# A change to a kernel

A Trainium2 kernel in raw Bass. Each change is traced through the code before it is run; then its result is given, and at the end why.

## The inputs

From the reference program:

~~~python
kernel_name = 'mk_prb_d1_jaxref_r8_15db8b'
_drawn_inputs = setup_inputs
def setup_inputs(seed: int=0):
    np.random.seed(seed)
    _w = jnp.asarray
    def _L0_attn_setup():
        import jax, jax.numpy as jnp
        import numpy as np
        B, S, D, H = (4, 256, 128, 16)
        DK = D // H
        def apply_rope(x, pos, inv_freq):
            sincos = pos[:, :, None].astype(jnp.float32) * inv_freq
            sin = jnp.repeat(jnp.sin(sincos), 2, axis=-1)[:, None]
            cos = jnp.repeat(jnp.cos(sincos), 2, axis=-1)[:, None]
            x_rot = jnp.stack([-x[..., 1::2], x[..., ::2]], axis=-1).reshape(x.shape)
            return x * cos + x_rot * sin
        key = jax.random.key(seed)
        ks = jax.random.split(key, 5)
        scale = 1.0 / np.sqrt(D)
        x = jax.random.normal(ks[0], (B, S, D), dtype=jnp.float32)
        W_q = jax.random.normal(ks[1], (D, D), dtype=jnp.float32) * scale
        W_k = jax.random.normal(ks[2], (D, D), dtype=jnp.float32) * scale
        W_v = jax.random.normal(ks[3], (D, D), dtype=jnp.float32) * scale
        W_o = jax.random.normal(ks[4], (D, D), dtype=jnp.float32) * scale
        return {'x': x, 'W_q': W_q, 'W_k': W_k, 'W_v': W_v, 'W_o': W_o}
    _L0_attn_in = _L0_attn_setup()
    def _L0_ffn_setup():
        import jax, jax.numpy as jnp
        import numpy as np
        E, K, D, F = (8, 2, 128, 512)
        EPS = 1e-06
        B, S = (2, 128)
        key = jax.random.key(seed)
        ks = jax.random.split(key, 6)
        s_in = 1.0 / np.sqrt(D)
        s_mid = 1.0 / np.sqrt(F)
        return {'x': jax.random.normal(ks[0], (B, S, D), dtype=jnp.float32), 'Wg': jax.random.normal(ks[1], (D, E), dtype=jnp.float32) * s_in, 'gamma': jnp.ones((E, D), dtype=jnp.float32), 'beta': jnp.zeros((E, D), dtype=jnp.float32), 'W1': jax.random.normal(ks[2], (E, D, F), dtype=jnp.float32) * s_in, 'b1': jnp.zeros((E, F), dtype=jnp.float32), 'W2': jax.random.normal(ks[3], (E, F, D), dtype=jnp.float32) * s_mid, 'b2': jnp.zeros((E, D), dtype=jnp.float32)}
    _L0_ffn_in = _L0_ffn_setup()
    _d = {'L0_attn_x': _L0_attn_in['x'], 'L0_attn_W_q': _L0_attn_in['W_q'], 'L0_attn_W_k': _L0_attn_in['W_k'], 'L0_attn_W_v': _L0_attn_in['W_v'], 'L0_attn_W_o': _L0_attn_in['W_o'], 'L0_ffn_Wg': _L0_ffn_in['Wg'], 'L0_ffn_gamma': _L0_ffn_in['gamma'], 'L0_ffn_beta': _L0_ffn_in['beta'], 'L0_ffn_W1': _L0_ffn_in['W1'], 'L0_ffn_b1': _L0_ffn_in['b1'], 'L0_ffn_W2': _L0_ffn_in['W2'], 'L0_ffn_b2': _L0_ffn_in['b2']}
    _x0 = _d['L0_attn_x']
    _d['L0_attn_x'] = jax.random.normal(jax.random.fold_in(jax.random.key(seed), 1), (4, 1024, 128), dtype=_x0.dtype)
    del _x0
    return _d
def setup_inputs(seed=0):
    import zlib
    import numpy as np
    out = dict(_drawn_inputs(seed))
    spreads = {'L0_ffn_gamma': (1.0, 0.2),
     'L0_ffn_beta': (0.0, 0.316),
     'L0_ffn_b1': (0.0, 0.319),
     'L0_ffn_b2': (0.0, 0.1)}
    factors = {}
    for name, (base, spread) in spreads.items():
        noise = np.random.default_rng([zlib.crc32(name.encode()), seed]).standard_normal(out[name].shape)
        drawn = base * np.exp(spread * noise) if base else spread * noise
        out[name] = jnp.asarray(drawn.astype(out[name].dtype))
    for name, factor in factors.items():
        out[name] = (out[name] * factor).astype(out[name].dtype)
    return out
~~~

## The kernel

This version passes the check below. Parts that the changes do not touch are left out, as marked.

~~~python
import math
from contextlib import ExitStack
import numpy as np
import concourse.bass as bass
from concourse import mybir
F32 = mybir.dt.float32
BF16 = mybir.dt.bfloat16
I32 = mybir.dt.int32
U32 = mybir.dt.uint32
ALU = mybir.AluOpType
ACT = mybir.ActivationFunctionType
AX = mybir.AxisListType
P = 128
B, S, D = 4, 1024, 128
H, DK = 16, 8
E, F = 8, 512
T = B * S // P
TB = S // P
CH = 512
PAIRS = B * H // 2
PB = PAIRS // B
PARTS = 3
ROWS = PARTS * PARTS * DK
KR = ROWS + PARTS
LOADS = 2 * PARTS * PARTS
KB = S // P
FC = F // P
SLOT_TILES = 72
BODY = 6
W_LEN = F + F + FC + 2 + D
W2_AT, B1_AT, GA_AT, BE_AT, B2_AT = F, 2 * F, 2 * F + FC, 2 * F + FC + 1, 2 * F + FC + 2
SCALE = 1.0 / math.sqrt(DK)
SAFE = 60.0
MID = 8
ITERS = PAIRS // 2
def build(nc, x_d, wq_d, wk_d, wv_d, wo_d, wg_d, gamma_d, beta_d, w1_d, b1_d, w2_d, b2_d, cos_d, sin_d, const_d,
          out_d):
    ctx = ExitStack()
    with ctx:
        def sb(name, shape, dt=F32):
            return ctx.enter_context(nc.sbuf_tensor(name, shape, dt))
        def sem(name):
            return ctx.enter_context(nc.semaphore(name))
        parts_d = [nc.dram_tensor(f"parts_{s}", [PARTS, PAIRS, 2 * DK, S], BF16, kind="Internal").ap()
                   for s in "qk"]
        xs_d = nc.dram_tensor("slot_in", [(SLOT_TILES + 1) * P, D], F32, kind="Internal").ap()
        ys_d = nc.dram_tensor("slot_out", [SLOT_TILES * P, D], F32, kind="Internal").ap()
# ... lines 48 to 53 left out
        ring = sb("ring", [P, 8, CH])
        prod_c = [ring[:, k, :] for k in range(4)]
        prod_s = [ring[:, 4 + k, :] for k in range(4)]
        probs = [ring[:, 2 * k:2 * k + 2, :] for k in range(4)]
        work = sb("work", [P, 3 * PARTS * CH // 2])
        part = work[:, :].bitcast(BF16).rearrange("p (k i c) -> p k i c", k=3, i=PARTS)
        cos = sb("cos", [P, S])
        sin = sb("sin", [P, S])
        const = sb("const", [P, 4 * P])
        ident, before = const[:, 0:P], const[:, P:2 * P]
        same_head = const[:, 2 * P:3 * P]
        iota_e, iota_t = const[:, 3 * P:3 * P + E], const[:, 3 * P + E:3 * P + E + SLOT_TILES + 1]
        ones = sb("ones", [P, P])
        wr = sb("wr", [P, 4, D])
        wT = sb("wT", [P, 4, D])
        wvg = sb("wvg", [P, D + E])
        woT = sb("woT", [P, D])
        rows = sb("rows", [P, D])
        w_all = sb("w_all", [P, E, W_LEN])
        w_tile = [sb(f"w_tile{k}", [P, W_LEN]) for k in range(3)]
        qs = [sb(f"qs{k}", [P, 2, S], BF16) for k in range(2)]
        ks = [sb(f"ks{k}", [P, 2, S], BF16) for k in range(2)]
        v_aug = [sb(f"v_aug{k}", [P, KB, 2, 32]) for k in range(2)]
        acc_s = sb("acc_s", [P, CH])
        rec = sb("rec", [P, 4, 4])
        stats = sb("stats", [P, T, 6])
# ... lines 80 to 87 left out
        exp_s = sb("exp_s", [P, 4, E])
        exp_i = sb("exp_i", [P, 2, E], I32)
        slot_f = sb("slot_f", [P, 2, T])
        slot = sb("slot", [P, 2, T], U32)
        owner_f = sb("owner_f", [1, 2, SLOT_TILES + 1])
        owner = sb("owner", [1, SLOT_TILES + 1], I32)
        peak = sb("peak", [P, 2, 2 * B])
        peak2 = sb("peak2", [P, 4, B])
        flag_f = sb("flag_f", [1, 2, 1])
        flag = sb("flag", [1, 1], I32)
        tiles = [work[:, k * P:(k + 1) * P] for k in range(3 * PARTS * CH // 2 // P)]
        xt, xsT, ys, oT, fin = tiles[0:3], tiles[3:5], tiles[5:7], tiles[7:9], tiles[0:4]
        hT = [work[:, (9 + FC * k) * P:(9 + FC * (k + 1)) * P].rearrange("p (c n) -> p c n", c=FC) for k in range(2)]
        mx = sb("mx", [P, 2 * TB])
        mrow = wr[0:2 * TB, 0:3, :]
        mpart = sb("mpart", [2 * TB, PARTS, P], BF16)
        sc = [ctx.enter_context(nc.psum_tensor(f"sc{k}", [P, 2 * CH], F32)) for k in range(3)]
        acc = [ctx.enter_context(nc.psum_tensor(f"acc{k}", [P, CH], F32)) for k in range(2)]
        x_in = [sem(f"x_in{b}") for b in range(B)]
        w_in, rows_in, const_in, rope_in, gate_in, exp_in = (
            sem(n) for n in ("w_in", "rows_in", "const_in", "rope_in", "gate_in", "exp_in"))
# ... lines 109 to 112 left out
        xtr, xtr_out, proj, rope_out, v_mm, v_out = (sem(n) for n in
                                                     ("xtr", "xtr_out", "proj", "rope_out", "v_mm", "v_out"))
        rope_sum, hi_ok, mid_in, mid_ok, lo_ok = (sem(n) for n in
                                                            ("rope_sum", "hi_ok", "mid_in", "mid_ok", "lo_ok"))
        part_out = [sem(f"part_out{k}") for k in range(3)]
        gap_ok, gate_exp, pick_ok, rank_mm, slot_ok, owner_ok = (sem(n) for n in
                                                                 ("gap_ok", "gate_exp", "pick_ok", "rank_mm",
                                                                  "slot_ok", "owner_ok"))
        bound_in, bound_mm, bound_ok, bound_tr, flag_ok = (sem(n) for n in
                                                           ("bound_in", "bound_mm", "bound_ok", "bound_tr",
                                                            "flag_ok"))
        base_ok = sem("base_ok")
        qk_in = [sem(f"qk_in{k}") for k in range(2)]
        v_ok, s_mm, e_ok, pv_mm, acc_ok, acc_tr, norm_ok = (sem(n) for n in
                                                                   ("v_ok", "s_mm", "e_ok", "pv_mm",
                                                                    "acc_ok", "acc_tr", "norm_ok"))
        m_mm, m_red, m_tr, m_split, m_in, m_chain, m_seen, rec_ok = (sem(n) for n in
# ... lines 130 to 138 left out
        block = ctx.enter_context(nc.Block())
        def wait(eng, s, value):
            if not isinstance(value, int) or value > 0:
                eng.wait_ge(s, value)
        def steps():
            return [(4 * b + 2 * c + s, b, c, s) for b in range(B) for c in range(2) for s in range(2)]
        def token_tile(batch, half, c):
            return batch * TB + half * (TB // 2) + c
        @block.sync
        def _(sp):
            for b in range(B):
                sp.dma_start(x[:, b * TB:(b + 1) * TB, :],
                             x_d[b].rearrange("(t p) d -> p t d", p=P)).then_inc(x_in[b], 16)
            sp.dma_start(cos[:, :], cos_d).then_inc(rope_in, 16)
            sp.dma_start(sin[:, :], sin_d).then_inc(rope_in, 16)
            for e in range(E):
                sp.dma_start(w_all[:, e, 0:F], w1_d[e]).then_inc(exp_in, 16)
                sp.dma_start(w_all[:, e, W2_AT:W2_AT + F].rearrange("p (c d) -> p c d", c=FC),
                             w2_d[e].rearrange("(c p) d -> p c d", p=P)).then_inc(exp_in, 16)
                sp.dma_start(w_all[:, e, B2_AT:B2_AT + D], b2_d[e:e + 1, :].to_broadcast([P, D])).then_inc(exp_in, 16)
            for n, b, c, s in steps():
                sp.wait_ge(lo_ok, n + 1)
                for i in range(PARTS):
                    dst = parts_d[s][i, b * PB:(b + 1) * PB, :, c * CH:(c + 1) * CH]
                    sp.dma_start(dst.rearrange("a r t -> (a r) t"), part[:, n % 3, i, :]).then_inc(part_out[n % 3], 16)
            def load_pair(p, k):
                wait(sp, s_mm, 16 * (p - 1))
                for side, dst in ((0, qs[k]), (1, ks[k])):
                    for i in range(PARTS):
                        for j in range(PARTS):
                            r = (PARTS * i + j) * DK
                            src = parts_d[side][(i, j)[side], bass.ds(p, 1), :, :]
                            src = src.rearrange("o (a d) t -> (o d) a t", a=2)
                            sp.dma_start(dst[r:r + DK, :, :], src).then_inc(qk_in[k], 16)
            for k in range(3):
                sp.wait_ge(part_out[k], 16 * PARTS * len(steps()[k::3]))
            sp.wait_ge(stack_ok, 1)
            load_pair(0, 0)
            load_pair(1, 1)
# ... lines 178 to 180 left out
            def tile_io(i, j):
                t = BODY * i + j
                wait(sp, xt_tr, t)
                sp.dma_start(xt[(j + 2) % 3], xs_d[bass.ds((t + 2) * P, P), :]).then_inc(xt_in[(j + 2) % 3], 16)
            def tile_store(i, j):
                t = BODY * i + j
                sp.wait_ge(y_ok, t + 1)
                sp.dma_start(ys_d[bass.ds(t * P, P), :], ys[j % 2]).then_inc(y_out[j % 2], 16)
            sp.wait_ge(scattered, 16 * 2 * T)
            for t in range(2):
                sp.dma_start(xt[t], xs_d[t * P:(t + 1) * P, :]).then_inc(xt_in[t], 16)
            for j in range(BODY):
                tile_io(0, j)
# ... lines 194 to 220 left out
        def _(pool):
# ... lines 222 to 231 left out
            for k in range(2):
                nc.gpsimd.memset(v_aug[k][:, :, :, DK:DK + 1], 1.0).then_inc(v_one, 1)
            for n, b, c, s in steps():
                pool.wait_ge(rope_out, 2 * (n + 1))
                nc.gpsimd.tensor_tensor(prod_c[n % 4], prod_c[n % 4], prod_s[n % 4], ALU.add).then_inc(rope_sum, 1)
            pool.wait_ge(xn_ok, T)
            pool.wait_ge(zeroed, 48)
            for t in range(T):
                nc.gpsimd.tensor_scalar(xh[:, t, :], xn[:, t, :], small[:, 7, t:t + 1], None,
                                        ALU.mult).then_inc(xh_ok, 1)
            pool.wait_ge(slot_ok, 2)
            pool.wait_ge(xh_ok, T)
            for t in range(T):
                for k in range(2):
                    pool.indirect_dma_start(out=xs_d[:, :],
                                            out_offset=bass.IndirectOffsetOnAxis(ap=slot[:, k, t:t + 1], axis=0),
                                            in_=xh[:, t, :], in_offset=None).then_inc(scattered, 16)
            pool.wait_ge(flag_ok, 1)
            fast = pool.value_load(flag[0:1, 0:1], min_val=0, max_val=1)
            def pair_io(p, k):
                wait(pool, pv_mm, 8 * (p - 1))
                nc.gpsimd.tensor_copy(v_aug[k][:, :, :, 0:DK],
                                      v_all[:, bass.ds(p, 1), :, :].rearrange("p o k (a d) -> p (o k) a d", a=2)
                                      ).then_inc(v_ok, 1)
                with pool.If(fast == 0):
                    pool.wait_ge(m_split, p + 1)
                    pool.sem_inc(m_seen)
                    for i in range(PARTS):
                        pool.dma_start(qs[k][ROWS + i:ROWS + i + 1, :, :].rearrange("o a (q c) -> o (a q) c", c=P),
                                       mpart[:, i, :]).then_inc(m_in, 16)
            pool.wait_ge(v_out, 4 * T)
            pool.wait_ge(v_one, 2)
            pair_io(0, 0)
# ... lines 265 to 280 left out
        def _(pe):
            pe.wait_ge(const_in, 16)
            pe.wait_ge(w_in, 64)
            for k in range(4):
                last = nc.tensor.transpose(sc[0][:, k * D:(k + 1) * D], wr[:, k, :], ident)
            last.then_inc(wtr, 1)
            pe.wait_ge(rows_in, 48)
            nc.tensor.transpose(sc[0][:, CH:CH + 48], rows[0:48, :], ident[0:48, 0:48]).then_inc(rtr, 1)
            pe.wait_ge(wtr_out, 6)
            pe.wait_ge(rtr_out, 3)
            pe.wait_ge(gate_in, 16)
            for b in range(B):
                pe.wait_ge(xn_ok, TB * (b + 1))
                wait(pe, xtr_out, b)
                for t in range(TB):
                    last = nc.tensor.transpose(sc[2][:, t * P:(t + 1) * P], xn[:, b * TB + t, :], ident)
                last.then_inc(xtr, 1)
                pe.wait_ge(xtr_out, b + 1)
                for c in range(2):
                    src = xnT[:, b * S + c * CH:b * S + (c + 1) * CH]
                    for s in range(2):
                        n = 4 * b + 2 * c + s
                        wait(pe, rope_out, 2 * (n - 1))
                        for r in range(2):
                            last = nc.tensor.matmul(sc[s][:, r * CH:(r + 1) * CH], wT[:, 2 * s + r, :], src,
                                                    start=True, stop=True)
                        last.then_inc(proj, 1)
                    for g in range(2):
                        q = 4 * b + 2 * c + g
                        wait(pe, v_out, 8 * (q - 1))
                        for u in range(2):
                            t = 2 * q + u
                            last = nc.tensor.matmul(acc[q % 2][:, u * (D + E):(u + 1) * (D + E)],
                                                    xnT[:, t * P:(t + 1) * P], wvg[:, :], start=True, stop=True)
                        last.then_inc(v_mm, 1)
            pe.wait_ge(pick_ok, 1)
            pe.wait_ge(v_out, 4 * T)
            nc.tensor.matmul(acc[0][:, 0:T * E], before, cnt[:, 0, :, :], start=True, stop=True)
            nc.tensor.matmul(acc[0][:, T * E:2 * T * E], ones[:, :], cnt[:, 0, :, :], start=True,
                             stop=True).then_inc(rank_mm, 1)
            pe.wait_ge(bound_in, 1)
            nc.tensor.matmul(acc[1][:, 0:B], same_head, peak2[:, 2, :], start=True, stop=True).then_inc(bound_mm, 1)
            pe.wait_ge(bound_ok, 1)
            nc.tensor.transpose(acc[1][0:1, P:2 * P], peak2[:, 3, 0:1], ident).then_inc(bound_tr, 1)
            pe.wait_ge(flag_ok, 1)
            pe.wait_ge(slot_ok, 2)
            fast = pe.value_load(flag[0:1, 0:1], min_val=0, max_val=1)
            def scores(k, u, a, kb):
                for half in range(2):
                    last = nc.tensor.matmul(sc[u][:, half * CH:(half + 1) * CH], ks[k][0:KR, a, kb * P:(kb + 1) * P],
                                            qs[k][0:KR, a, half * CH:(half + 1) * CH], start=True, stop=True)
                last.then_inc(s_mm, 1)
            def maxima(p, k):
                wait(pe, e_ok, 16 * p)
                for n in range(2 * TB):
                    a, q = n // TB, n % TB
                    if n >= 2:
                        pe.wait_ge(m_red, 16 * p + n - 1)
                    for half in range(2):
                        last = nc.tensor.matmul(sc[n % 2][:, half * CH:(half + 1) * CH],
                                                qs[k][0:ROWS, a, q * P:(q + 1) * P],
                                                ks[k][0:ROWS, a, half * CH:(half + 1) * CH], start=True, stop=True)
                    last.then_inc(m_mm, 1)
                pe.wait_ge(m_red, 16 * (p + 1))
                nc.tensor.transpose(sc[2][0:2 * TB, 0:P], mx[:, :], ident).then_inc(m_tr, 1)
                pe.wait_ge(m_in, 48 * (p + 1))
            def enter_pair(i, k):
                p = 2 * i + k
                pe.wait_ge(qk_in[k], 16 * LOADS * (i + 1))
                with pe.If(fast == 0):
                    maxima(p, k)
            def untangle(p, k):
                pe.wait_ge(acc_ok, p + 1)
                for c in range(4):
                    last = nc.tensor.transpose(acc[k][:, c * P:(c + 1) * P], acc_s[:, c * P:(c + 1) * P], ident)
                last.then_inc(acc_tr, 1)
            def attend(i, first, last_iter):
                for s in range(2 * KB):
# ... lines 359 to 373 left out
                    if kb == 0:
                        pe.wait_ge(v_ok, p + 1)
                        if not (first and k == 0):
                            wait(pe, norm_ok, p - 1)
                    pe.wait_ge(e_ok, 32 * i + 2 * s + 2)
                    for a in range(2):
# ... lines 380 to 393 left out
            def tile_in(i, j):
                pe.wait_ge(xt_in[j % 3], 16 * (BODY // 3 * i + j // 3 + 1))
                nc.tensor.transpose(sc[2][:, (j % 2) * CH:(j % 2) * CH + P], xt[j % 3], ident).then_inc(xt_tr, 1)
            def layer_one(t, j):
                pe.wait_ge(xsT_ok, t + 1)
                for c in range(FC):
                    mm = nc.tensor.matmul(sc[0][:, (j % 2) * CH + c * P:(j % 2) * CH + (c + 1) * P],
                                          w_tile[j % 3][:, c * P:(c + 1) * P], xsT[j % 2],
                                          start=True, stop=True)
                mm.then_inc(h_mm, 1)
            def layer_two(t, j):
                pe.wait_ge(relu_ok, t + 1)
                wait(pe, y_ok, t - 1)
                for c in range(FC):
                    mm = nc.tensor.matmul(sc[1][:, (j % 2) * CH:(j % 2) * CH + D], hT[j % 2][:, c, :],
                                          w_tile[j % 3][:, W2_AT + c * D:W2_AT + (c + 1) * D],
                                          start=(c == 0), stop=(c == FC - 1))
                mm.then_inc(y_mm, 1)
            def expert_body(i, first):
                for j in range(BODY):
                    t = BODY * i + j
                    tile_in(i, j + 1)
                    layer_one(t, j)
                    if not (first and j == 0):
                        layer_two(t - 1, j + BODY - 1)
# ... lines 419 to 431 left out
            for t in range(T):
                b, q = t // TB, t % TB
                wait(pe, oT_ok, t - 1)
                nc.tensor.transpose(sc[0][:, (t % 2) * CH:(t % 2) * CH + P], att[:, b, q, :],
                                    ident).then_inc(o_tr, 1)
                if t > 0:
                    project(pe, t - 1, sc, oT, woT, oT_ok, fin_ok, o_mm, nc, wait)
            project(pe, T - 1, sc, oT, woT, oT_ok, fin_ok, o_mm, nc, wait)
        @block.scalar
        def _(act):
            act.dma_start(const[:, :], const_d).then_inc(const_in, 16)
            for k, w in enumerate((wq_d, wk_d, wv_d, wo_d)):
                act.dma_start(wr[:, k, :], w).then_inc(w_in, 16)
            act.dma_start(rows[0:32, :], b1_d.rearrange("e (c p) -> (e c) p", p=P)).then_inc(rows_in, 16)
            act.dma_start(rows[32:40, :], gamma_d).then_inc(rows_in, 16)
            act.dma_start(rows[40:48, :], beta_d).then_inc(rows_in, 16)
            act.dma_start(wvg[:, D:D + E], wg_d).then_inc(gate_in, 16)
            for k in range(2):
                act.wait_ge(ln_var, k + 1)
                nc.scalar.activation(small[:, 9 + k, :], small[:, 3 + 2 * k, :], ACT.Sqrt).then_inc(ln_sqrt, 1)
            def high(n):
                act.wait_ge(rope_sum, n + 1)
                wait(act, part_out[n % 3], 16 * PARTS * (n // 3))
                nc.scalar.copy(part[:, n % 3, 0, :], prod_c[n % 4]).then_inc(hi_ok, 1)
            def middle(n):
                act.wait_ge(mid_in, n + 1)
                nc.scalar.copy(part[:, n % 3, 1, :], prod_c[n % 4]).then_inc(mid_ok, 1)
            def columns(b):
                act.wait_ge(xtr, b + 1)
                nc.scalar.copy(xnT[:, b * S:(b + 1) * S], sc[2][:, :]).then_inc(xtr_out, 1)
            columns(0)
            for b in range(B):
                for c in range(2):
                    for g in range(2):
                        n = 4 * b + 2 * c + g
                        high(n)
                        q = n
                        act.wait_ge(v_mm, q + 1)
                        for u in range(2):
                            t = 2 * q + u
                            src = acc[q % 2][:, u * (D + E):(u + 1) * (D + E)]
                            nc.scalar.copy(v_all[:, b * PB:(b + 1) * PB, t % TB, :],
                                           src[:, 0:D].rearrange("p (a w) -> p a w", a=PB)).then_inc(v_out, 2)
                            nc.scalar.copy(score[:, t, :], src[:, D:D + E]).then_inc(v_out, 2)
                        if c == 1 and g == 1 and b + 1 < B:
                            columns(b + 1)
                        middle(n)
            act.wait_ge(gap_ok, 1)
            nc.scalar.activation(small[:, 1, :], small[:, 0, :], ACT.Exp).then_inc(gate_exp, 1)
            def attend(i):
                for u in range(4 * KB):
                    s = u // 2
                    act.wait_ge(s_mm, 32 * i + u + 1)
                    if u % 2 == 0:
                        wait(act, pv_mm, 16 * i + s - 1)
                    nc.scalar.activation(probs[u % 4], sc[u % 32 % 3][:, :].rearrange("p (h c) -> p h c", h=2),
                                         ACT.Exp, scale=SCALE).then_inc(e_ok, 1)
            act.wait_ge(flag_ok, 1)
            attend(0)
            with act.Fori(1, MID) as i:
                attend(i)
            def exp_unit(i, u):
                act.wait_ge(s_mm, 32 * i + u + 1)
                if u % 2 == 0:
                    wait(act, pv_mm, 16 * i + u // 2 - 1)
                nc.scalar.activation(probs[u % 4], sc[u % 3][:, :].rearrange("p (h c) -> p h c", h=2),
                                     ACT.Exp, scale=SCALE).then_inc(e_ok, 1)
            exp_unit(MID, 0)
            exp_unit(MID, 1)
            def relu(i, j):
                t = BODY * i + j
                act.wait_ge(h_mm, t + 1)
                wait(act, y_mm, t - 1)
                for c in range(FC):
                    a = nc.scalar.activation(hT[j % 2][:, c, :], sc[0][:, (j % 2) * CH + c * P:
                                                                       (j % 2) * CH + (c + 1) * P],
                                             ACT.Relu, bias=w_tile[j % 3][:, B1_AT + c:B1_AT + c + 1])
                a.then_inc(relu_ok, 1)
# ... lines 510 to 518 left out
            for t in range(T):
                act.wait_ge(o_tr, t + 1)
                wait(act, o_mm, t - 1)
                nc.scalar.copy(oT[t % 2], sc[0][:, (t % 2) * CH:(t % 2) * CH + P]).then_inc(oT_ok, 1)
        @block.vector
        def _(v):
            chain = [0]
            def link(ins):
                chain[0] += 1
                ins.then_inc(dve, 1)
                v.wait_ge(dve, chain[0])
            nc.vector.memset(ones[:, :], 1.0)
            for k in range(2):
                nc.vector.memset(qs[k][64:96, :, :], 0.0)
                last = nc.vector.memset(ks[k][64:96, :, :], 1.0)
            last.then_inc(stack_ok, 1)
            for b in range(B):
                v.wait_ge(x_in[b], 16)
# ... lines 537 to 543 left out
            def inverse_root(k, dst):
                val, rec_ = small[:, 2 + 2 * k, :], small[:, 3 + 2 * k, :]
                nc.vector.reciprocal(rec_, val).then_inc(ln_var, 1)
                y0, tmp, y = small[:, 9 + k, :], small[:, 11, :], small[:, dst, :]
                v.wait_ge(ln_sqrt, k + 1)
                link(nc.vector.tensor_tensor(tmp, y0, y0, ALU.mult))
                link(nc.vector.tensor_tensor(tmp, tmp, val, ALU.mult))
                link(nc.vector.tensor_scalar(tmp, tmp, -0.5, 1.5, ALU.mult, ALU.add))
                link(nc.vector.tensor_tensor(y, y0, tmp, ALU.mult))
# ... lines 553 to 560 left out
            for t in range(T):
                nc.vector.tensor_scalar(xn[:, t, :], x[:, t, :], small[:, 6, t:t + 1], small[:, 8, t:t + 1],
                                        ALU.mult, ALU.subtract).then_inc(xn_ok, 1)
            v.wait_ge(wtr, 1)
            ps = sc[0][:, 0:4 * D].rearrange("p (k d) -> p k d", k=4)
# ... lines 566 to 573 left out
            v.wait_ge(rtr, 1)
            nc.vector.tensor_copy(w_all[:, :, B1_AT:B1_AT + FC],
                                  sc[0][:, CH:CH + 32].rearrange("p (e c) -> p e c", e=E)).then_inc(rtr_out, 1)
            nc.vector.tensor_copy(w_all[:, :, GA_AT], sc[0][:, CH + 32:CH + 40]).then_inc(rtr_out, 1)
            nc.vector.tensor_copy(w_all[:, :, BE_AT], sc[0][:, CH + 40:CH + 48]).then_inc(rtr_out, 1)
            v.wait_ge(rope_in, 32)
            def rotate(n, c, s):
                v.wait_ge(proj, n + 1)
                wait(v, lo_ok, n - 3)
                pos = slice(c * CH, (c + 1) * CH)
                nc.vector.tensor_tensor(prod_c[n % 4], sc[s][:, 0:CH], cos[:, pos], ALU.mult).then_inc(rope_out, 1)
                nc.vector.tensor_tensor(prod_s[n % 4], sc[s][:, CH:2 * CH], sin[:, pos], ALU.mult
                                        ).then_inc(rope_out, 1)
            def rest_one(n, b, c, s):
                v.wait_ge(rope_sum, n + 1)
                nc.vector.reduce_max(peak[:, s, 2 * b + c:2 * b + c + 1], prod_c[n % 4], AX.X,
                                     apply_absolute_value=True)
                v.wait_ge(hi_ok, n + 1)
                nc.vector.tensor_tensor(prod_c[n % 4], prod_c[n % 4], part[:, n % 3, 0, :], ALU.subtract
                                        ).then_inc(mid_in, 1)
            def rest_two(n):
                v.wait_ge(mid_ok, n + 1)
                nc.vector.tensor_tensor(part[:, n % 3, 2, :], prod_c[n % 4], part[:, n % 3, 1, :], ALU.subtract
                                        ).then_inc(lo_ok, 1)
            order = steps()
            for n, b, c, s in order:
                rotate(n, c, s)
                if n >= 1:
                    rest_one(*order[n - 1])
                if n >= 2:
                    rest_two(n - 2)
            rest_one(*order[-1])
            rest_two(len(order) - 2)
            rest_two(len(order) - 1)
            v.wait_ge(lo_ok, 4 * B)
            for s in range(2):
                link(nc.vector.reduce_max(peak2[:, s, :], peak[:, s, :].rearrange("p (b c) -> p b c", c=2), AX.X))
            nc.vector.tensor_tensor(peak2[:, 2, :], peak2[:, 0, :], peak2[:, 1, :], ALU.mult).then_inc(bound_in, 1)
            v.wait_ge(v_out, 4 * T)
            for t in range(T):
                last = nc.vector.max(top[:, t, :], score[:, t, :])
            link(last)
            for t in range(T):
                last = nc.vector.max_index(topi[:, t, :], top[:, t, :], score[:, t, :])
# ... lines 618 to 625 left out
            v.wait_ge(gate_exp, 1)
            e, w1, w2, ws = small[:, 1, :], small[:, 2, :], small[:, 3, :], small[:, 4, :]
            link(nc.vector.tensor_scalar(w2, e, 1.0, None, ALU.add))
            link(nc.vector.reciprocal(w1, w2))
            link(nc.vector.tensor_tensor(w2, e, w1, ALU.mult))
            link(nc.vector.tensor_tensor(ws, w1, w2, ALU.add))
            v.wait_ge(bound_mm, 1)
            nc.vector.reduce_max(peak2[:, 3, 0:1], acc[1][:, 0:B], AX.X).then_inc(bound_ok, 1)
            v.wait_ge(bound_tr, 1)
            link(nc.vector.reduce_max(flag_f[:, 0, :], acc[1][0:1, P:2 * P], AX.X))
            link(nc.vector.tensor_scalar(flag_f[:, 1, :], flag_f[:, 0, :], SAFE / SCALE, None, ALU.is_le))
            nc.vector.tensor_copy(flag[:, :], flag_f[:, 1, :]).then_inc(flag_ok, 1)
            v.wait_ge(rank_mm, 1)
            link(nc.vector.tensor_copy(cnt[:, 1, :, :],
                                       acc[0][:, T * E:2 * T * E].rearrange("p (t e) -> p t e", e=E)))
            a, shift = 1, 1
            while shift < T:
# ... lines 643 to 681 left out
            for t in range(T):
                nc.vector.scalar_tensor_tensor(out=x[:, t, :], in0=xn[:, t, :], scalar=small[:, 4, t:t + 1],
                                               in1=x[:, t, :], op0=ALU.mult, op1=ALU.add).then_inc(base_ok, 1)
            v.wait_ge(owner_ok, 1)
            v.wait_ge(flag_ok, 1)
            fast = v.value_load(flag[0:1, 0:1], min_val=0, max_val=1)
            def maxima(p):
                for n in range(2 * TB):
                    v.wait_ge(m_mm, 16 * p + n + 1)
                    nc.vector.reduce_max(mx[:, n:n + 1], sc[n % 2][:, :], AX.X).then_inc(m_red, 1)
                v.wait_ge(m_tr, p + 1)
                wait(v, m_in, 48 * p)
                base = 5 * p
                nc.vector.tensor_scalar(mrow[:, 0, :], sc[2][0:2 * TB, 0:P], -1.0, None, ALU.mult).then_inc(m_chain, 1)
                v.wait_ge(m_chain, base + 1)
                nc.vector.tensor_copy(mpart[:, 0, :], mrow[:, 0, :]).then_inc(m_chain, 1)
# ... lines 698 to 722 left out
            def take(p, k):
                v.wait_ge(pv_mm, 8 * (p + 1))
                nc.vector.tensor_copy(acc_s[:, :], acc[k][:, :]).then_inc(acc_ok, 1)
            def attend(i, first, last_iter):
                for k in range(2):
                    p = 2 * i + k
                    if not (first and k == 0):
                        normalise(p - 1, 1 - k)
                    if not (last_iter and k == 1):
                        with v.If(fast == 0):
                            maxima(p + 1)
                    take(p, k)
# ... lines 735 to 737 left out
            with v.Fori(1, MID) as i:
                attend(i, False, False)
            v.wait_ge(exp_in, 16 * 3 * E)
            def weights(t, j):
                e = v.value_load(owner[0:1, bass.ds(t, 1)], min_val=0, max_val=E - 1)
                wait(v, y_ok, t - 2)
                nc.vector.tensor_copy(w_tile[j % 3][:, :],
                                      w_all[:, bass.ds(e, 1), :].rearrange("p o w -> p (o w)")).then_inc(w_ok, 1)
            def columns(t, j):
                v.wait_ge(xt_tr, t + 1)
                v.wait_ge(w_ok, t + 1)
                wait(v, h_mm, t - 1)
                nc.vector.tensor_scalar(xsT[j % 2], sc[2][:, (j % 2) * CH:(j % 2) * CH + P],
                                        w_tile[j % 3][:, GA_AT:GA_AT + 1], w_tile[j % 3][:, BE_AT:BE_AT + 1],
                                        ALU.mult, ALU.add).then_inc(xsT_ok, 1)
            def rows_out(i, j):
                t = BODY * i + j
                v.wait_ge(y_mm, t + 1)
                wait(v, y_out[j % 2], 16 * (BODY // 2 * i + j // 2))
                nc.vector.tensor_tensor(ys[j % 2], sc[1][:, (j % 2) * CH:(j % 2) * CH + D],
                                        w_tile[j % 3][:, B2_AT:B2_AT + D], ALU.add).then_inc(y_ok, 1)
            def expert_body(i, first):
                for j in range(BODY):
                    t = BODY * i + j
                    weights(t + 1, j + 1)
                    columns(t + 1, j + 1)
                    if not (first and j == 0):
                        rows_out(i, j - 1)
# ... lines 766 to 775 left out
            for t in range(T):
# ... lines 777 to 781 left out
                v.wait_ge(o_mm, t + 1)
                wait(v, fin_out[t % 4], 16 * (t // 4))
                nc.vector.tensor_tensor(fin[t % 4], sc[1][:, (t % 2) * CH:(t % 2) * CH + D], x[:, t, :],
                                        ALU.add).then_inc(fin_ok, 1)
def project(pe, t, sc, oT, woT, oT_ok, fin_ok, o_mm, nc, wait):
    pe.wait_ge(oT_ok, t + 1)
    wait(pe, fin_ok, t - 1)
    nc.tensor.matmul(sc[1][:, (t % 2) * CH:(t % 2) * CH + D], oT[t % 2], woT[:, :], start=True,
                     stop=True).then_inc(o_mm, 1)
def rope_tables():
    inv_freq = (np.float32(1.0) / np.power(np.float32(10000.0), np.arange(0, DK, 2, dtype=np.float32)
                                           / np.float32(DK))).astype(np.float32)
    angle = np.arange(S, dtype=np.float32)[None, :] * np.tile(np.repeat(inv_freq, 2), H)[:, None]
    return np.cos(angle).astype(np.float32), np.sin(angle).astype(np.float32)
def constants():
    c = np.zeros((P, 4 * P), np.float32)
    i = np.arange(P)
    c[:, 0:P] = np.eye(P)
    c[:, P:2 * P] = i[:, None] < i[None, :]
    c[:, 2 * P:3 * P] = (i[:, None] // DK) == (i[None, :] // DK)
    c[:, 3 * P:3 * P + E] = np.arange(E)
    c[:, 3 * P + E:3 * P + E + SLOT_TILES + 1] = np.arange(SLOT_TILES + 1)
    return c
INPUTS = ["L0_attn_x", "L0_attn_W_q", "L0_attn_W_k", "L0_attn_W_v", "L0_attn_W_o", "L0_ffn_Wg", "L0_ffn_gamma",
          "L0_ffn_beta", "L0_ffn_W1", "L0_ffn_b1", "L0_ffn_W2", "L0_ffn_b2"]
def kernel(**inputs):
# ... lines 808 to 811 left out
    cos, sin = rope_tables()
    given = [(n, np.ascontiguousarray(inputs[n])) for n in INPUTS]
    given += [("rope_cos", cos), ("rope_sin", sin), ("shape_constants", constants())]
    for name, a in given:
        arrays[name] = a
        args.append(nc.dram_tensor(name, a.shape, mybir.dt.from_np(a.dtype), kind="ExternalInput").ap())
    args.append(nc.dram_tensor("out", (B, S, D), F32, kind="ExternalOutput").ap())
# ... lines 819 to 821 left out
~~~

## The check

Each version is built for the chip and then run in the instruction-level simulator with its race detector on. The run must end, and the outputs must be finite and agree with the reference within bounds. A version can fail by a data race, a semaphore race, a deadlock, NaN or inf, wrong values, a read of memory that it has not written, or a refusal by the build. The simulator fills memory that was never written with NaN and refuses most reads of bytes that still belong to an earlier tile.

## Change 1, to the kernel above

~~~diff
--- before.py
+++ after.py
@@ -57,11 +57,11 @@
         probs = [ring[:, 2 * k:2 * k + 2, :] for k in range(4)]
         work = sb("work", [P, 3 * PARTS * CH // 2])
         part = work[:, :].bitcast(BF16).rearrange("p (k i c) -> p k i c", k=3, i=PARTS)
-        cos = sb("cos", [P, S])
-        sin = sb("sin", [P, S])
+        tables = sb("tables", [P, 3 * W_LEN])
+        cos, sin = tables[:, 0:S], tables[:, S:2 * S]
         const = sb("const", [P, 4 * P])
         ident, before = const[:, 0:P], const[:, P:2 * P]
-        same_head = const[:, 2 * P:3 * P]
+        head_row = const[:, 2 * P:2 * P + 32]
         iota_e, iota_t = const[:, 3 * P:3 * P + E], const[:, 3 * P + E:3 * P + E + SLOT_TILES + 1]
         ones = sb("ones", [P, P])
         wr = sb("wr", [P, 4, D])
@@ -70,7 +70,7 @@
         woT = sb("woT", [P, D])
         rows = sb("rows", [P, D])
         w_all = sb("w_all", [P, E, W_LEN])
-        w_tile = [sb(f"w_tile{k}", [P, W_LEN]) for k in range(3)]
+        w_tile = [tables[:, k * W_LEN:(k + 1) * W_LEN] for k in range(3)]
         qs = [sb(f"qs{k}", [P, 2, S], BF16) for k in range(2)]
         ks = [sb(f"ks{k}", [P, 2, S], BF16) for k in range(2)]
         v_aug = [sb(f"v_aug{k}", [P, KB, 2, 32]) for k in range(2)]
@@ -91,8 +91,11 @@
         slot = sb("slot", [P, 2, T], U32)
         owner_f = sb("owner_f", [1, 2, SLOT_TILES + 1])
         owner = sb("owner", [1, SLOT_TILES + 1], I32)
-        peak = sb("peak", [P, 2, 2 * B])
-        peak2 = sb("peak2", [P, 4, B])
+        head_of = sb("head_of", [P, 32], BF16)
+        square = [sb(f"square{k}", [P, CH], BF16) for k in range(2)]
+        norms = sb("norms", [P, B])
+        norm_b = sb("norm_b", [B, 3, H])
+        norm_m = sb("norm_m", [B, 1])
         flag_f = sb("flag_f", [1, 2, 1])
         flag = sb("flag", [1, 1], I32)
         tiles = [work[:, k * P:(k + 1) * P] for k in range(3 * PARTS * CH // 2 // P)]
@@ -118,9 +121,9 @@
         gap_ok, gate_exp, pick_ok, rank_mm, slot_ok, owner_ok = (sem(n) for n in
                                                                  ("gap_ok", "gate_exp", "pick_ok", "rank_mm",
                                                                   "slot_ok", "owner_ok"))
-        bound_in, bound_mm, bound_ok, bound_tr, flag_ok = (sem(n) for n in
-                                                           ("bound_in", "bound_mm", "bound_ok", "bound_tr",
-                                                            "flag_ok"))
+        sq_ok, norm_mm, norm_in, bound_tr, bound_ok, bound_tr2, flag_ok, head_ok = (
+            sem(n) for n in ("sq_ok", "norm_mm", "norm_in", "bound_tr", "bound_ok", "bound_tr2", "flag_ok",
+                             "head_ok"))
         base_ok = sem("base_ok")
         qk_in = [sem(f"qk_in{k}") for k in range(2)]
         v_ok, s_mm, e_ok, pv_mm, acc_ok, acc_tr, norm_ok = (sem(n) for n in
@@ -149,8 +152,8 @@
             for b in range(B):
                 sp.dma_start(x[:, b * TB:(b + 1) * TB, :],
                              x_d[b].rearrange("(t p) d -> p t d", p=P)).then_inc(x_in[b], 16)
-            sp.dma_start(cos[:, :], cos_d).then_inc(rope_in, 16)
-            sp.dma_start(sin[:, :], sin_d).then_inc(rope_in, 16)
+            sp.dma_start(cos, cos_d).then_inc(rope_in, 16)
+            sp.dma_start(sin, sin_d).then_inc(rope_in, 16)
             for e in range(E):
                 sp.dma_start(w_all[:, e, 0:F], w1_d[e]).then_inc(exp_in, 16)
                 sp.dma_start(w_all[:, e, W2_AT:W2_AT + F].rearrange("p (c d) -> p c d", c=FC),
@@ -286,6 +289,14 @@
             last.then_inc(wtr, 1)
             pe.wait_ge(rows_in, 48)
             nc.tensor.transpose(sc[0][:, CH:CH + 48], rows[0:48, :], ident[0:48, 0:48]).then_inc(rtr, 1)
+            def head_norms(n):
+                b, c, s = n // 4, n // 2 % 2, n % 2
+                pe.wait_ge(sq_ok, n + 1)
+                wait(pe, norm_in, b)
+                j = 32 * (2 * s + c)
+                nc.tensor.matmul(acc[1][j:j + 32, :], head_of[:, :], square[s][:, :], start=True,
+                                 stop=True).then_inc(norm_mm, 1)
+            pe.wait_ge(head_ok, 1)
             pe.wait_ge(wtr_out, 6)
             pe.wait_ge(rtr_out, 3)
             pe.wait_ge(gate_in, 16)
@@ -307,21 +318,24 @@
                         last.then_inc(proj, 1)
                     for g in range(2):
                         q = 4 * b + 2 * c + g
-                        wait(pe, v_out, 8 * (q - 1))
+                        if q > 0:
+                            head_norms(q - 1)
+                        wait(pe, v_out, 8 * q)
                         for u in range(2):
                             t = 2 * q + u
-                            last = nc.tensor.matmul(acc[q % 2][:, u * (D + E):(u + 1) * (D + E)],
+                            last = nc.tensor.matmul(acc[0][:, u * (D + E):(u + 1) * (D + E)],
                                                     xnT[:, t * P:(t + 1) * P], wvg[:, :], start=True, stop=True)
                         last.then_inc(v_mm, 1)
+            head_norms(4 * B - 1)
             pe.wait_ge(pick_ok, 1)
             pe.wait_ge(v_out, 4 * T)
             nc.tensor.matmul(acc[0][:, 0:T * E], before, cnt[:, 0, :, :], start=True, stop=True)
             nc.tensor.matmul(acc[0][:, T * E:2 * T * E], ones[:, :], cnt[:, 0, :, :], start=True,
                              stop=True).then_inc(rank_mm, 1)
-            pe.wait_ge(bound_in, 1)
-            nc.tensor.matmul(acc[1][:, 0:B], same_head, peak2[:, 2, :], start=True, stop=True).then_inc(bound_mm, 1)
+            pe.wait_ge(norm_in, B)
+            nc.tensor.transpose(acc[1][0:B, 0:P], norms[:, :], ident).then_inc(bound_tr, 1)
             pe.wait_ge(bound_ok, 1)
-            nc.tensor.transpose(acc[1][0:1, P:2 * P], peak2[:, 3, 0:1], ident).then_inc(bound_tr, 1)
+            nc.tensor.transpose(acc[1][0:1, P:P + B], norm_m[:, :], ident[0:B, 0:B]).then_inc(bound_tr2, 1)
             pe.wait_ge(flag_ok, 1)
             pe.wait_ge(slot_ok, 2)
             fast = pe.value_load(flag[0:1, 0:1], min_val=0, max_val=1)
@@ -453,6 +467,9 @@
                 act.wait_ge(rope_sum, n + 1)
                 wait(act, part_out[n % 3], 16 * PARTS * (n // 3))
                 nc.scalar.copy(part[:, n % 3, 0, :], prod_c[n % 4]).then_inc(hi_ok, 1)
+            def squares(n):
+                wait(act, norm_mm, n - 1)
+                nc.scalar.activation(square[n % 2][:, :], prod_c[n % 4], ACT.Square).then_inc(sq_ok, 1)
             def middle(n):
                 act.wait_ge(mid_in, n + 1)
                 nc.scalar.copy(part[:, n % 3, 1, :], prod_c[n % 4]).then_inc(mid_ok, 1)
@@ -465,11 +482,12 @@
                     for g in range(2):
                         n = 4 * b + 2 * c + g
                         high(n)
+                        squares(n)
                         q = n
                         act.wait_ge(v_mm, q + 1)
                         for u in range(2):
                             t = 2 * q + u
-                            src = acc[q % 2][:, u * (D + E):(u + 1) * (D + E)]
+                            src = acc[0][:, u * (D + E):(u + 1) * (D + E)]
                             nc.scalar.copy(v_all[:, b * PB:(b + 1) * PB, t % TB, :],
                                            src[:, 0:D].rearrange("p (a w) -> p a w", a=PB)).then_inc(v_out, 2)
                             nc.scalar.copy(score[:, t, :], src[:, D:D + E]).then_inc(v_out, 2)
@@ -577,6 +595,7 @@
             nc.vector.tensor_copy(w_all[:, :, GA_AT], sc[0][:, CH + 32:CH + 40]).then_inc(rtr_out, 1)
             nc.vector.tensor_copy(w_all[:, :, BE_AT], sc[0][:, CH + 40:CH + 48]).then_inc(rtr_out, 1)
             v.wait_ge(rope_in, 32)
+            nc.vector.tensor_copy(head_of[:, :], head_row).then_inc(head_ok, 1)
             def rotate(n, c, s):
                 v.wait_ge(proj, n + 1)
                 wait(v, lo_ok, n - 3)
@@ -586,9 +605,8 @@
                                         ).then_inc(rope_out, 1)
             def rest_one(n, b, c, s):
                 v.wait_ge(rope_sum, n + 1)
-                nc.vector.reduce_max(peak[:, s, 2 * b + c:2 * b + c + 1], prod_c[n % 4], AX.X,
-                                     apply_absolute_value=True)
                 v.wait_ge(hi_ok, n + 1)
+                v.wait_ge(sq_ok, n + 1)
                 nc.vector.tensor_tensor(prod_c[n % 4], prod_c[n % 4], part[:, n % 3, 0, :], ALU.subtract
                                         ).then_inc(mid_in, 1)
             def rest_two(n):
@@ -596,7 +614,12 @@
                 nc.vector.tensor_tensor(part[:, n % 3, 2, :], prod_c[n % 4], part[:, n % 3, 1, :], ALU.subtract
                                         ).then_inc(lo_ok, 1)
             order = steps()
+            def batch_norms(b):
+                v.wait_ge(norm_mm, 4 * (b + 1))
+                nc.vector.reduce_max(norms[:, b:b + 1], acc[1][:, :], AX.X).then_inc(norm_in, 1)
             for n, b, c, s in order:
+                if n % 4 == 1 and b > 0:
+                    batch_norms(b - 1)
                 rotate(n, c, s)
                 if n >= 1:
                     rest_one(*order[n - 1])
@@ -605,10 +628,7 @@
             rest_one(*order[-1])
             rest_two(len(order) - 2)
             rest_two(len(order) - 1)
-            v.wait_ge(lo_ok, 4 * B)
-            for s in range(2):
-                link(nc.vector.reduce_max(peak2[:, s, :], peak[:, s, :].rearrange("p (b c) -> p b c", c=2), AX.X))
-            nc.vector.tensor_tensor(peak2[:, 2, :], peak2[:, 0, :], peak2[:, 1, :], ALU.mult).then_inc(bound_in, 1)
+            batch_norms(B - 1)
             v.wait_ge(v_out, 4 * T)
             for t in range(T):
                 last = nc.vector.max(top[:, t, :], score[:, t, :])
@@ -629,11 +649,15 @@
             link(nc.vector.reciprocal(w1, w2))
             link(nc.vector.tensor_tensor(w2, e, w1, ALU.mult))
             link(nc.vector.tensor_tensor(ws, w1, w2, ALU.add))
-            v.wait_ge(bound_mm, 1)
-            nc.vector.reduce_max(peak2[:, 3, 0:1], acc[1][:, 0:B], AX.X).then_inc(bound_ok, 1)
             v.wait_ge(bound_tr, 1)
-            link(nc.vector.reduce_max(flag_f[:, 0, :], acc[1][0:1, P:2 * P], AX.X))
-            link(nc.vector.tensor_scalar(flag_f[:, 1, :], flag_f[:, 0, :], SAFE / SCALE, None, ALU.is_le))
+            rows4 = acc[1][0:B, 0:P].rearrange("b (s c h) -> b s c h", s=2, c=2)
+            for k in range(2):
+                link(nc.vector.reduce_max(norm_b[:, k, :], rows4[:, k, :, 0:H].rearrange("b c h -> b h c"), AX.X))
+            link(nc.vector.tensor_tensor(norm_b[:, 2, :], norm_b[:, 0, :], norm_b[:, 1, :], ALU.mult))
+            nc.vector.reduce_max(norm_m[:, :], norm_b[:, 2, :], AX.X).then_inc(bound_ok, 1)
+            v.wait_ge(bound_tr2, 1)
+            link(nc.vector.reduce_max(flag_f[:, 0, :], acc[1][0:1, P:P + B], AX.X))
+            link(nc.vector.tensor_scalar(flag_f[:, 1, :], flag_f[:, 0, :], (SAFE / SCALE) ** 2, None, ALU.is_le))
             nc.vector.tensor_copy(flag[:, :], flag_f[:, 1, :]).then_inc(flag_ok, 1)
             v.wait_ge(rank_mm, 1)
             link(nc.vector.tensor_copy(cnt[:, 1, :, :],
@@ -741,7 +765,7 @@
             def weights(t, j):
                 e = v.value_load(owner[0:1, bass.ds(t, 1)], min_val=0, max_val=E - 1)
                 wait(v, y_ok, t - 2)
-                nc.vector.tensor_copy(w_tile[j % 3][:, :],
+                nc.vector.tensor_copy(w_tile[j % 3],
                                       w_all[:, bass.ds(e, 1), :].rearrange("p o w -> p (o w)")).then_inc(w_ok, 1)
             def columns(t, j):
                 v.wait_ge(xt_tr, t + 1)
@@ -798,7 +822,7 @@
     i = np.arange(P)
     c[:, 0:P] = np.eye(P)
     c[:, P:2 * P] = i[:, None] < i[None, :]
-    c[:, 2 * P:3 * P] = (i[:, None] // DK) == (i[None, :] // DK)
+    c[:, 2 * P:2 * P + H] = (i[:, None] // DK) == np.arange(H)[None, :]
     c[:, 3 * P:3 * P + E] = np.arange(E)
     c[:, 3 * P + E:3 * P + E + SLOT_TILES + 1] = np.arange(SLOT_TILES + 1)
     return c
~~~

### Trace

1. The diff, hunk by hunk.
- `cos` and `sin` become columns 0:1024 and 1024:2048 of `tables` [128, 3474]; `same_head` becomes `head_row` (32 columns).
- `w_tile[k]` becomes columns 1158k to 1158(k+1) of `tables`.
- `peak` and `peak2` go; `head_of`, two `square` buffers (bf16), `norms`, `norm_b`, `norm_m` arrive.
- Semaphores: `bound_in`, `bound_mm` go; `sq_ok`, `norm_mm`, `norm_in`, `bound_tr2`, `head_ok` arrive.
- sync: DMA destinations renamed.
- tensor: `head_norms(n)` writes `acc[1]`; V projections use `acc[0]` only, with `wait(pe, v_out, 8 * q)`; the bound tail becomes two transposes.
- scalar: `squares(n)` after `high(n)`; V source is `acc[0]`.
- vector: copy to `head_of`; `sq_ok` wait in `rest_one`; `batch_norms`; the `lo_ok` wait and old bound go; a new flag chain.
- `constants()` has H indicator columns.

2. Space and overlay. `cos`, `sin` and three `w_tile` took 8192 + 13896 bytes per partition; `tables` takes 13896. The squares and small tiles add about 2.5 KiB, so the total shrinks. The overlay raises a question: can a weight copy land on `cos` while `rotate` still reads it? The readers are vector instructions that increment `rope_out`; the pool waits `2 * (n + 1)` and increments `rope_sum`, on which `rest_one(n)` waits on the vector queue, up to n = 15. Every read has thus completed before the later `tensor_copy(w_tile[j % 3], ...)`, defined after attention. The table DMAs are finished at `v.wait_ge(rope_in, 32)`, the full count of two DMAs.

3. `head_of`. The vector copies `head_row` after `v.wait_ge(wtr, 1)`; the transposes behind `wtr` followed `pe.wait_ge(const_in, 16)`, so the constants have landed. Columns 16:32 are zeros from `np.zeros`, not unwritten. PE waits `head_ok` only after issuing `wtr` and `rtr`, the PE increments the vector needs before the copy. No circle there.

4. Operands of `head_norms`. Stationary is [128, 32] bf16, moving [128, 512] bf16, output fp32 [32, 512], exactly one bank. j = 32·(2s+c) gives 0, 64, 32, 96 for n%4 = 0, 1, 2, 3. The Trainium skill's TensorE page allows an output start partition at 0/32/64/96 as the column tile. Its PSUM page makes the cleared region the bank by the written quadrants, so `start=True` in one quadrant leaves the other three alone. Four calls cover all 128 partitions, and `reduce_max` over `acc[1][:, :]` reads nothing unwritten.

5. Square buffers and `prod_c`. `squares(n)` follows `high(n)` on the scalar queue, hence `rope_sum >= n+1`. For n = 2 it waits `norm_mm >= 1`, so matmul 0 has finished with `square[0]`; for n = 15 it waits 14, covering matmul 13. `rest_one` overwrites `prod_c[n % 4]` only after `sq_ok >= n+1`; the next `rotate` into it waits `lo_ok` at n-3. Both directions are held.

6. Start of the pipeline. PE issues projections 0 and 1, then V 0 with no wait, then `head_norms(0)` needing `sq_ok` 1. Rotate 0 and the pool sum give the scalar engine `high(0)` and `squares(0)`; it then needs `v_mm` 1, already issued. Its copies bring `v_out` to 8, which V 1 needs. `middle(0)` needs `rest_one(0)`, which follows rotate 1 and projection 1, already issued. The single `acc[0]` bank is safe: V q waits for all 8q increments of its readers.

7. Batch boundary. Scalar at n = 3 runs `columns(1)` before `middle(3)`; PE reaches those transposes after V 3, with no need of `middle(3)`. Projection 5 needs `rope_out` 8, that is rotate 3, already reachable. Question: does `batch_norms(0)`, placed before rotate 5, block what it awaits? It needs `norm_mm` 4, from `head_norms(3)` at q = 4, after projections 4 and 5. That call needs `sq_ok` 4, from `squares(3)`, whose `norm_mm >= 2` was met. Rotate 5 is not in this path. Then `norm_in` becomes 1 and `head_norms(4)` may overwrite `acc[1]`; its `sq_ok` 5 comes from scalar n = 4 after `middle(3)`, whose `rest_one(3)` precedes `batch_norms(0)`. It flows.

8. Middle and last trips. The same pattern recurs at n = 9 and 13, for batches 1 and 2. At the end `head_norms(15)` needs `sq_ok` 16 and `norm_in` 3; scalar n = 15 needs V 15, issued before it. `batch_norms(3)` follows all rests and precedes the pick chain that PE awaits at `pick_ok`, while PE issues `head_norms(15)` before that wait. No cycle.

9. Removed waits. `v.wait_ge(lo_ok, 4 * B)` went with `peak`. Does anything rely on it? The last `part` writes still reach sync through `lo_ok`, then `part_out`, loads, `qk_in` and PE. The `probs` writes over `ring` wait on `s_mm`, behind that chain. `bound_in` is replaced by `norm_in`, so `norms` is written before its transpose.

10. Flag chain. The transpose of `norms` [128, 4] gives [4, 128] after `norm_in` 4. `rows4` splits columns as (s, c, 32), matching j. The two maxima over c go through `link`; their product is linked before the maximum into `norm_m`; `bound_ok` covers all vector reads before PE writes `acc[1][0:1, 128:132]`. Input [4, 1] with `ident[0:4, 0:4]` has matching shapes. `bound_tr2` precedes the last read. Each vector instruction has at most one PSUM tensor input.

11. Meaning. The maximum |q|²·|k|² against `(SAFE / SCALE) ** 2` is a Cauchy bound on scaled scores of 60. Rounding squares to bf16 shifts it by under one percent, and exp in fp32 has headroom near 88. On the fast path rows 72:75 hold q = 0 and k = 1 from the memsets, adding zero to scores. Parts of `attend`, `maxima` and `normalise` are not printed; the diff does not alter them.

12. Each new semaphore has one producing engine and only rises. Square is a filler function of every table set class described for cheap functions only by example; its legality as an ACTIVATE function is listed in the ScalarE page. The riskiest new access is `head_norms(4)` rewriting `acc[1]` while the vector reduces it; `wait(pe, norm_in, b)` closes it. The forecast is that the check will pass.

Verdict before the run: it passes the check (chance of passing: 86 in 100).

### Result

The version passed the check.

## Why change 1 passed

A near version deadlocked:

~~~text
DeadlockException: Deadlock detected!
simulate(): machine quiescent with 35 timeline(s) still parked — deadlock:
  core 0 I-1235: parked on SemWait { wait: SyncWait { sync_type: semaphore, id: 148, ant_name: Some("norm_in"), wait_mode: sem_ge_imm, wait_value: Some(1), wait_reg: None }, receive_overhead_ns: 29 }
  core 0 I-3324: parked on SemWait { wait: SyncWait { sync_type: semaphore, id: 126, ant_name: Some("xtr"), wait_mode: sem_ge_imm, wait_value: Some(2), wait_reg: None }, receive_overhead_ns: 8 }
[cut]
~~~

From that version to this one (the hunks that bear on the fault; one other is left out):

~~~diff
--- before.py
+++ after.py
@@ -290,4 +290,12 @@
             pe.wait_ge(rows_in, 48)
             nc.tensor.transpose(sc[0][:, CH:CH + 48], rows[0:48, :], ident[0:48, 0:48]).then_inc(rtr, 1)
+            def head_norms(n):
+                b, c, s = n // 4, n // 2 % 2, n % 2
+                pe.wait_ge(sq_ok, n + 1)
+                wait(pe, norm_in, b)
+                j = 32 * (2 * s + c)
+                nc.tensor.matmul(acc[1][j:j + 32, :], head_of[:, :], square[s][:, :], start=True,
+                                 stop=True).then_inc(norm_mm, 1)
+            pe.wait_ge(head_ok, 1)
             pe.wait_ge(wtr_out, 6)
             pe.wait_ge(rtr_out, 3)
@@ -295,5 +303,5 @@
             for b in range(B):
                 pe.wait_ge(xn_ok, TB * (b + 1))
-                wait(pe, norm_in, b)
+                wait(pe, xtr_out, b)
                 for t in range(TB):
                     last = nc.tensor.transpose(sc[2][:, t * P:(t + 1) * P], xn[:, b * TB + t, :], ident)
@@ -311,18 +319,13 @@
                     for g in range(2):
                         q = 4 * b + 2 * c + g
-                        wait(pe, v_out, 8 * (q - 1))
+                        if q > 0:
+                            head_norms(q - 1)
+                        wait(pe, v_out, 8 * q)
                         for u in range(2):
                             t = 2 * q + u
-                            last = nc.tensor.matmul(acc[q % 2][:, u * (D + E):(u + 1) * (D + E)],
+                            last = nc.tensor.matmul(acc[0][:, u * (D + E):(u + 1) * (D + E)],
                                                     xnT[:, t * P:(t + 1) * P], wvg[:, :], start=True, stop=True)
                         last.then_inc(v_mm, 1)
-                for c in range(2):
-                    for s in range(2):
-                        pe.wait_ge(head_ok, 1)
-                        pe.wait_ge(sq_ok, 4 * b + 2 * c + s + 1)
-                        j = 2 * s + c
-                        last = nc.tensor.matmul(sc[2][32 * j:32 * j + 32, 0:CH], head_of[:, :],
-                                                square[s][:, :], start=True, stop=True)
-                        last.then_inc(norm_mm, 1)
+            head_norms(4 * B - 1)
             pe.wait_ge(pick_ok, 1)
             pe.wait_ge(v_out, 4 * T)
@@ -614,5 +617,5 @@
             def batch_norms(b):
                 v.wait_ge(norm_mm, 4 * (b + 1))
-                nc.vector.reduce_max(norms[:, b:b + 1], sc[2][:, 0:CH], AX.X).then_inc(norm_in, 1)
+                nc.vector.reduce_max(norms[:, b:b + 1], acc[1][:, :], AX.X).then_inc(norm_in, 1)
             for n, b, c, s in order:
                 if n % 4 == 1 and b > 0:
~~~

The easiest place to break is the cycle between the tensor and vector queues at a batch boundary. `batch_norms(0)` sits in the vector loop at n = 5, behind `rotate(4)`, and `rotate(4)` waits for `proj` 5, which is projection 4, the first of batch 1. If the tensor queue asks for `norm_in` before issuing that projection, neither can move.

The near version did so: it kept the norms in `sc[2]`, which the next batch's transposes overwrite, and put `wait(pe, norm_in, b)` ahead of them. The message shows `norm_in` parked at 1, the value of that wait at b = 1 and of no other wait printed, and `xtr` parked at 2, which is `columns(1)` on the scalar queue waiting for those transposes.

Here the norms lie in `acc[1]`, so the batch head needs, besides its unchanged `xn_ok` wait, only `wait(pe, xtr_out, b)`. The `norm_in` wait moved into `head_norms`. It first binds in `head_norms(4)`, at q = 5, after projections 4 and 5 and after `head_norms(3)`, which raises `norm_mm` to the 4 that `batch_norms(0)` needs. The same wait keeps `acc[1]` from being overwritten while it is reduced.

The rule comes from the code's queue order and semaphore counts; the message confirms the parked values. The result is a simulator result; a run on a chip is not run.

The trace in hindsight. Step 7 decided it: it places `head_norms(3)` at q = 4 after projections 4 and 5 and finds that `batch_norms(0)` does not block what it awaits. It does not spell out that `batch_norms(0)` also stands behind `rotate(4)` and so behind projection 4, the very link that closed the near version's cycle; its order of projections covers it. Step 12 names the `acc[1]` overwrite and the line that closes it. Step 12 calls Square a filler function of every table set; the ScalarE page names only relu, copy, identity and abs as such, and lists Square merely as an activation function, so that remark is unsupported, though the verdict does not rest on it. Step 2's 2.5 KiB is loose: the printed shapes add 2324 bytes per partition, about 2.3 KiB, and the total still shrinks. No other step is stated falsely. The pass settles, for the simulator, the doubts on the `tables` overlay, the four output quadrants and the Square activation. Step 11 says that parts of `attend`, `maxima` and `normalise` are not printed; the diff shows no edit in them.

To carry over. When a buffer-reuse wait is added to an in-order queue, check that the increment it needs does not sit, on the other engine's queue, behind work that this queue issues only after the wait.
